# A change to a kernel

A Trainium2 kernel in raw Bass. Each change is traced through the code before it is run; then its result is given, and at the end why.

## The inputs

From the reference program:

~~~python
kernel_name = 'mk_macaron_d2_jaxref_r8_8a33c1'
~~~

The reference program's inputs, by name, type and shape:

~~~text
L0_attn_x: float32 [4, 512, 128]
L0_attn_in_proj_w: float32 [512, 128]
L0_attn_conv_w: float32 [256, 1, 4]
L0_attn_conv_b: float32 [256]
L0_attn_x_proj_w: float32 [33, 256]
L0_attn_dt_proj_w: float32 [256, 1]
L0_attn_dt_proj_b: float32 [256]
L0_attn_A_log: float32 [256, 16]
L0_attn_D: float32 [256]
L0_attn_out_proj_w: float32 [128, 256]
L0_ffn_w1_w: float32 [512, 128]
L0_ffn_w1_s: float32 [512]
L0_ffn_w2_w: float32 [512, 128]
L0_ffn_w2_s: float32 [512]
L0_ffn_h1_w: float32 [512, 512]
L0_ffn_h1_s: float32 [512]
L0_ffn_h2_w: float32 [512, 512]
L0_ffn_h2_s: float32 [512]
L0_ffn_w3_w: float32 [128, 512]
L0_ffn_w3_s: float32 [128]
L1_attn_Wq: float32 [128, 1024]
L1_attn_bq: float32 [1024]
L1_attn_Wkv: float32 [128, 256]
L1_attn_bkv: float32 [256]
L1_attn_Wo: float32 [1024, 128]
L1_ffn_gate_w: float32 [64, 128]
L1_ffn_gate_bias: float32 [64]
L1_ffn_Wg: float32 [64, 88, 128]
L1_ffn_Wu: float32 [64, 88, 128]
L1_ffn_Wd: float32 [64, 128, 88]
L1_ffn_Sg: float32 [176, 128]
L1_ffn_Su: float32 [176, 128]
L1_ffn_Sd: float32 [128, 176]
~~~

## The kernel

This version passes the check below. Parts that the changes do not touch are left out, as marked.

~~~python
from contextlib import ExitStack
import numpy as np
import concourse.bass as bass
from concourse import mybir
P = 128
T = 512
NB = 4
NT = T * NB
HID = 512
HC = HID // P
DS = 16
MC = 2
HEADS = 8
E, I = 64, 88
NG = 8
CH = E * I // P
PAIRS = CH // 2
DU_DVE = 2
NTT = NT // P
EPS = 1e-5
MASKED = 1e30
GONE = -3e38
F32 = mybir.dt.float32
F32R = mybir.dt.float32r
ACT = mybir.ActivationFunctionType
ALU = mybir.AluOpType
AX = mybir.AxisListType.X
C_W1, C_W2, C_H1, C_H2, C_W3 = 0, 4, 8, 12, 16
C_CONV, C_CB, C_DTW, C_DTB, C_D = 17, 25, 27, 29, 31
C_ALOG, C_BQ, C_BK, C_EPS = 33, 65, 73, 74
NCOL = 75
R_GB, R_BV, NROW = 0, 64, 192
K_ID, K_MASK, K_PE, K_TIE, K_ID64, K_ID32, NCONST = 0, 128, 256, 768, 832, 896, 928
W_G, W_U, W_H1, W_H2, W_3, NW = 0, 512, 1024, 3072, 5120, 5632
M_IN, M_X, M_OUT, NM = 0, 512, 578, 834
A_Q, A_K, A_V, A_O, NA = 0, 1024, 1152, 1280, 2304
S_R, S_G, S_U, NS = 0, 64, 240, 416
def program(nc, d):
    ctx = ExitStack()
    with ctx:
        def keeper(stack):
            return lambda name, shape, dt=F32: stack.enter_context(nc.sbuf_tensor(name, shape, dt))
        def sem(name):
            return ctx.enter_context(nc.semaphore(name))
        sb = keeper(ctx)
        x = sb("x", [P, NT])
        with ExitStack() as s:
            m_h = keeper(s)("m_h", [P, 4, T])
            m_hc = keeper(s)("m_hc", [P, 4, T])
        xn_hi = sb("xn_hi", [P, NT], F32R)
        xn_lo = sb("xn_lo", [P, NT], F32R)
        ln_c = sb("ln_c", [P, NT])
        ln_t = sb("ln_t", [P, NT])
        cols = sb("cols", [P, NCOL])
        rows = sb("rows", [P, NROW])
        const = sb("const", [P, NCONST])
        mean_w = sb("mean_w", [P, P])
        rstd = sb("rstd", [P, NTT])
        unused = sb("unused", [P, 1])
        w3_half = sb("w3_half", [P, 1])
        neg_a = sb("neg_a", [P, MC * DS])
        with ExitStack() as layer:
            lb = keeper(layer)
            wh, wl = lb("wh", [P, NW], F32R), lb("wl", [P, NW], F32R)
            with ExitStack() as s:
                fb = keeper(s)
                w_raw = fb("w_raw", [P, NW])
                f_s = fb("f_s", [P, HC, T])
                f_h = fb("f_h", [P, HC, T])
                hid_hi = fb("hid_hi", [P, 3, HC, T], F32R)
                hid_lo = fb("hid_lo", [P, 3, HC, T], F32R)
            with ExitStack() as s:
                fb = keeper(s)
                m_raw = fb("m_raw", [P, 2 * T])
                dt_b = m_raw[:, :].rearrange("p (m t) -> p m t", m=MC)
                mh, ml = fb("mh", [P, NM], F32R), fb("ml", [P, NM], F32R)
                dtw_hi = fb("dtw_hi", [P, MC, P], F32R)
                dtw_lo = fb("dtw_lo", [P, MC, P], F32R)
                sel_bc = fb("sel_bc", [P, 2 * DS, P], F32R)
                bc = fb("bc", [P, NT], F32R)
                xc = fb("xc", [P, MC, NT])
                sz = fb("sz", [P, MC, NT])
                dt = fb("dt", [P, MC, NT])
                du = fb("du", [P, MC, NT])
                g_hi = fb("g_hi", [P, MC, T], F32R)
                g_lo = fb("g_lo", [P, MC, T], F32R)
                m_y = fb("m_y", [P, MC, T])
                m_c = fb("m_c", [P, 2, T])
                m_db = ln_c[:, :].rearrange("p (k t) -> p k t", k=4)
                m_da = ln_t[:, :].rearrange("p (k t) -> p k t", k=4)
        with ExitStack() as layer:
            lb = keeper(layer)
            ah, al = lb("ah", [P, NA], F32R), lb("al", [P, NA], F32R)
            sh, sl = lb("sh", [P, NS], F32R), lb("sl", [P, NS], F32R)
# ... lines 95 to 105 stand in the diff
                r_t = fb("r_t", [P, NTT * E])
                r_u = fb("r_u", [P, NTT * E])
                r_small = fb("r_small", [P, 4, NTT * NG])
                rw_cat = fb("rw_cat", [P, NTT, 2, E])
                e_s = fb("e_s", [P, 4, T])
                e_p = fb("e_p", [P, 2, T])
                e_h = fb("e_h", [P, 4, T])
                e_hi = fb("e_hi", [P, 4, T], F32R)
                e_lo = fb("e_lo", [P, 4, T], F32R)
            with ExitStack() as s:
                fb = keeper(s)
                xb_hi, xb_lo = fb("xb_hi", [P, T], F32R), fb("xb_lo", [P, T], F32R)
                k_hi, k_lo = fb("k_hi", [P, T], F32R), fb("k_lo", [P, T], F32R)
                v_hi, v_lo = fb("v_hi", [P, 4, P], F32R), fb("v_lo", [P, 4, P], F32R)
                kv32 = fb("kv32", [P, 2, T])
                q32 = fb("q32", [P, 2, T])
                q_hi, q_lo = fb("q_hi", [P, 2, T], F32R), fb("q_lo", [P, 2, T], F32R)
                p32 = fb("p32", [P, 4, T])
                pt_hi, pt_lo = fb("pt_hi", [P, 3, T], F32R), fb("pt_lo", [P, 3, T], F32R)
                o_hi, o_lo = fb("o_hi", [P, 2, T], F32R), fb("o_lo", [P, 2, T], F32R)
                o32 = fb("o32", [P, T])
                k_add = fb("k_add", [P, T])
                st = fb("st", [P, 2, 3, 4])
                maskr, idr = fb("maskr", [P, P], F32R), fb("idr", [P, P], F32R)
        ps = ctx.enter_context(nc.psum_tensor("ps", [P, 8, T], F32))
        ident = const[:, K_ID:K_ID + P]
        loaded = sem("loaded")
        ffn_in = [sem(f"ffn_in{k}") for k in range(3)]
        ones_set = sem("ones_set")
        w_split = sem("w_split")
        w_hi_c = sem("w_hi_c")
        w_split_c = sem("w_split_c")
        stored = sem("stored")
        phase_end = sem("phase_end")
        a_in, a_hi, a_lo = sem("a_in"), sem("a_hi"), sem("a_lo")
        class Signals:
            def __init__(self, sems, base):
                self.sems, self.base = sems, base
            def __getitem__(self, name):
                return self.sems[name]
            def __call__(self, name, n):
                return self.sems[name], self.base[name] + n
        def group(tag, counts, runs):
            sems = {n: sem(f"{tag}_{n}") for n in counts}
            primed.extend(sems.values())
            return [Signals(sems, {n: 1 + k * c for n, c in counts.items()}) for k in range(runs)]
        primed, primed_all = [], sem("primed_all")
        TILES = 2 * NB + CH * NB
        ROUTE_STEPS = 25
        LN = group("ln", dict.fromkeys("mean centred squared var dev inv diag spread normed xn_hi xn_lo".split(), NB), 6)
        F1, F2 = group("ffn", {"gate": 4 * NB, "up": 4 * NB, "silu": 4 * NB, "hidden": 4 * NB, "mid": 8 * NB, "gelu": 8 * NB,
                               "hid_hi": 12 * NB, "hid_lo": 12 * NB, "out": NB, "x_new": NB}, 2)
        E1, E2 = group("moe", {"raw_in0": 32 * PAIRS, "raw_in1": 32 * PAIRS, "small_in": 32, "small_hi": 2, "small_lo": 2,
                               "logits": 2, "scores": 2, "route": ROUTE_STEPS, "routed": 2, "rw_t": 4, "rwt": 4,
                               "spread": CH * NB, "w_hi": 2 * CH, "w_lo": 2 * CH, "x_new": NB}
                       | dict.fromkeys("gate up silu gated weighted h_hi h_lo down".split(), TILES), 2)
        M, = group("mix", dict.fromkeys((
            "raw_in w_hi w_lo dt_w sel_set inproj zproj biased conv xc sz xc_hi xc_lo bcdt "
            "bc_hi bc_lo v nabs e ln dt du du_pool b_spread c_spread da db h c_copy hc y_sum ylin "
            "gated g_hi g_lo out x_new aexp bc_zero dt_b").split(), 0), 1)
        A, = group("att", dict.fromkeys((
            "mask k_add xb_hi xb_lo kp vp k32 k_hi k_lo v32 v_hi v_lo qp q32 q_hi q_lo s "
            "min p inv pn pt pt_hi pt_lo o o32 o_hi o_lo y x_new").split(), 0), 1)
        block = ctx.enter_context(nc.Block())
        def end_phase(eng):
            eng.drain().then_inc(phase_end, 1)
        def start_phase(eng, k):
            eng.wait_ge(phase_end, 4 * k)
        def cut(b):
            return slice(b * T, (b + 1) * T)
        def mm3(pe, out, w_hi, w_lo, x_hi, x_lo, start, stop):
            pe.matmul(out, w_hi, x_hi, start=start, stop=False, skip_group_check=True)
            pe.matmul(out, w_hi, x_lo, start=False, stop=False, skip_group_check=True)
            return pe.matmul(out, w_lo, x_hi, start=False, stop=stop, skip_group_check=True)
        def split_hi(act, hi, full):
            return act.activation(hi, full, ACT.Identity)
        def split_lo(eng, lo, full, hi):
            return eng.tensor_tensor(lo, full, hi.bitcast(F32), ALU.subtract)
        def ln_pe(pe, L):
            def mean(b):
                pe.matmul(ps[:, b, :], mean_w[:, :], x[:, cut(b)], start=True, stop=True).then_inc(L["mean"], 1)
# ... lines 187 to 243 left out
            def high(b):
                act.wait_ge(*L("normed", b + 1))
                split_hi(act, xn_hi[:, cut(b)], ln_c[:, cut(b)]).then_inc(L["xn_hi"], 1)
            square(0)
            square(1)
            deviation(0)
            square(2)
            deviation(1)
            high(0)
            square(3)
            deviation(2)
            high(1)
            deviation(3)
            high(2)
            high(3)
        def ln_pool(pool, L):
            for b in range(NB):
                pool.wait_ge(*L("xn_hi", b + 1))
                split_lo(pool, xn_lo[:, cut(b)], ln_c[:, cut(b)], xn_hi[:, cut(b)]).then_inc(L["xn_lo"], 1)
        MEAN_BANK, VAR_BANK, SPREAD_BANK = 4, 6, 7
        one_c, one_t, one_r = ln_c[:, 0:T], ln_t[:, 0:T], rstd[:, 0:4]
        def one_mean(pe, L, blk, bank=MEAN_BANK):
            pe.matmul(ps[:, bank, :], mean_w[:, :], x[:, blk], start=True, stop=True).then_inc(L["mean"], 1)
        def one_var(pe, L, b, bank=VAR_BANK):
            pe.wait_ge(*L("squared", b + 1))
            for t in range(4):
                last = pe.matmul(ps[:, bank, t:t + 1], one_t[:, t * P:(t + 1) * P], mean_w[:, 0:1], start=True, stop=True, skip_group_check=True)
            last.then_inc(L["var"], 1)
        def one_spread(pe, L, b, bank=SPREAD_BANK):
            pe.wait_ge(*L("diag", b + 1))
            pe.matmul(ps[:, bank, :], mean_w[:, :], one_t, start=True, stop=True).then_inc(L["spread"], 1)
        def one_centre(dve, L, b, blk, bank=MEAN_BANK):
            dve.wait_ge(*L("mean", b + 1))
            dve.wait_ge(*L("xn_lo", b))
            dve.tensor_tensor(one_c, x[:, blk], ps[:, bank, :], ALU.subtract).then_inc(L["centred"], 1)
        def one_diagonal(dve, L, b):
            dve.wait_ge(*L("dev", b + 1))
            dve.reciprocal(one_r, one_r).then_inc(L["inv"], 1)
            dve.wait_ge(*L("inv", b + 1))
            dve.scalar_tensor_tensor(one_t.rearrange("p (t n) -> p t n", t=4), ident.unsqueeze(1).broadcast_to([P, 4, P]),
                                     float(P), one_r.unsqueeze(2).broadcast_to([P, 4, P]), ALU.mult, ALU.mult).then_inc(L["diag"], 1)
        def one_normalise(dve, L, b, bank=SPREAD_BANK):
            dve.wait_ge(*L("spread", b + 1))
            dve.tensor_tensor(one_c, one_c, ps[:, bank, :], ALU.mult).then_inc(L["normed"], 1)
        def one_square(act, L, b):
            act.wait_ge(*L("centred", b + 1))
            act.activation(one_t, one_c, ACT.Square).then_inc(L["squared"], 1)
        def one_deviation(act, L, b, bank=VAR_BANK):
            act.wait_ge(*L("var", b + 1))
            act.activation(one_r, ps[:, bank, 0:4], ACT.Sqrt, bias=cols[:, C_EPS:C_EPS + 1]).then_inc(L["dev"], 1)
        def one_high(act, L, b, blk):
            act.wait_ge(*L("normed", b + 1))
            act.wait_ge(primed_all, 1)
            split_hi(act, xn_hi[:, blk], one_c).then_inc(L["xn_hi"], 1)
        def one_low(pool, L, b, blk):
            pool.wait_ge(*L("xn_hi", b + 1))
            split_lo(pool, xn_lo[:, blk], one_c, xn_hi[:, blk]).then_inc(L["xn_lo"], 1)
        LAST = NB - 1
        def last_dve(dve, L):
            one_centre(dve, L, LAST, cut(LAST))
            one_diagonal(dve, L, LAST)
            one_normalise(dve, L, LAST)
        def last_act(act, L):
            one_square(act, L, LAST)
            one_deviation(act, L, LAST)
            one_high(act, L, LAST, cut(LAST))
        def ffn_blocks(eng, block_):
            block_(0, cut(0), None)
            with eng.Fori(1, NB) as i:
                block_(i, bass.ds(i * T, T), bass.ds((i - 1) * T, T))
        def ffn_pe(pe, S, L, N):
            def block_(i, blk, before):
                pe.wait_ge(*L("xn_lo", i + 1))
                for o in range(HC):
                    g = slice(W_G + o * P, W_G + (o + 1) * P)
                    u = slice(W_U + o * P, W_U + (o + 1) * P)
                    if o == 3:
                        pe.wait_ge(*S("x_new", i))
                    mm3(pe, ps[:, o, :], wh[:, g], wl[:, g], xn_hi[:, blk], xn_lo[:, blk], True, True).then_inc(S["gate"], 1)
                    mm3(pe, ps[:, 4 + o, :], wh[:, u], wl[:, u], xn_hi[:, blk], xn_lo[:, blk], True, True).then_inc(S["up"], 1)
# ... lines 324 to 331 stand in the diff
                            if k == 0:
# ... lines 333 to 338 stand in the diff
                            if before is not None and layer_ == 1 and k == 0 and o == 3:
                                pe.wait_ge(*N("normed", i))
                            w = slice(w0 + k * HID + o * P, w0 + k * HID + (o + 1) * P)
                            last = mm3(pe, ps[:, bank + o, :], wh[:, w], wl[:, w], hid_hi[:, layer_, k, :],
                                       hid_lo[:, layer_, k, :], k == 0, k == HC - 1)
                            if k == HC - 1:
                                last.then_inc(S["mid"], 1)
                for k in range(HC):
                    pe.wait_ge(*S("hid_lo", 12 * i + 8 + k + 1))
                    w = slice(W_3 + k * P, W_3 + (k + 1) * P)
                    last = mm3(pe, ps[:, 3, :], wh[:, w], wl[:, w], hid_hi[:, 2, k, :], hid_lo[:, 2, k, :], k == 0, k == HC - 1)
                last.then_inc(S["out"], 1)
            banks_free(pe, L)
            ffn_blocks(pe, block_)
        def ffn_act(act, S, N):
            def block_(i, blk, before):
                for o in range(HC):
                    act.wait_ge(*S("gate", 4 * i + o + 1))
                    act.activation(f_s[:, o, :], ps[:, o, :], ACT.Silu, scale=cols[:, C_W1 + o:C_W1 + o + 1]).then_inc(S["silu"], 1)
                if before is not None:
                    one_square(act, N, i - 1)
                    one_deviation(act, N, i - 1)
                act.activation(unused[:, :], cols[:, 0:1], ACT.Gelu)
                for layer_, (c0, bank) in enumerate(((C_H1, 0), (C_H2, 4))):
                    for o in range(HC):
                        act.wait_ge(*S("mid", 8 * i + 4 * layer_ + o + 1))
                        act.wait_ge(*S("hid_lo", 12 * i + 4 * layer_ + o + 1))
                        act.activation(f_h[:, o, :], ps[:, bank + o, :], ACT.Gelu, scale=cols[:, c0 + o:c0 + o + 1]).then_inc(S["gelu"], 1)
                    if before is not None and layer_ == 0:
                        one_high(act, N, i - 1, before)
                act.activation(unused[:, :], cols[:, 0:1], ACT.Silu)
            ffn_blocks(act, block_)
        def ffn_dve(dve, S, N):
            def split(i, layer_, o):
                q = 4 * layer_ + o
                dve.tensor_copy(hid_hi[:, layer_, o, :], f_h[:, o, :]).then_inc(S["hid_hi"], 1)
                dve.wait_ge(*S("hid_hi", 12 * i + q + 1))
                split_lo(dve, hid_lo[:, layer_, o, :], f_h[:, o, :], hid_hi[:, layer_, o, :]).then_inc(S["hid_lo"], 1)
            def block_(i, blk, before):
                for o in range(HC):
                    dve.wait_ge(*S("up", 4 * i + o + 1))
                    dve.wait_ge(*S("silu", 4 * i + o + 1))
                    dve.scalar_tensor_tensor(f_h[:, o, :], ps[:, 4 + o, :], cols[:, C_W2 + o:C_W2 + o + 1], f_s[:, o, :],
                                             ALU.mult, ALU.mult).then_inc(S["hidden"], 1)
                    dve.wait_ge(*S("hidden", 4 * i + o + 1))
                    split(i, 0, o)
                    if before is not None and o == 0:
                        one_centre(dve, N, i - 1, before)
                if before is not None:
                    one_diagonal(dve, N, i - 1)
                    one_normalise(dve, N, i - 1)
                for layer_ in (1, 2):
                    for o in range(HC):
                        dve.wait_ge(*S("gelu", 8 * i + 4 * (layer_ - 1) + o + 1))
                        split(i, layer_, o)
                dve.wait_ge(*S("out", i + 1))
                dve.scalar_tensor_tensor(x[:, blk], ps[:, 3, :], w3_half[:, :], x[:, blk], ALU.mult, ALU.add).then_inc(S["x_new"], 1)
            ffn_blocks(dve, block_)
        def ffn_pool(pool, N):
            with pool.Fori(0, NB - 1) as i:
                one_low(pool, N, i, bass.ds(i * T, T))
        ITEMS, HEAD = DS * MC, 8
        DEEP = 4
        def after(eng, name, n):
            if not isinstance(n, int) or n > 0:
                eng.wait_ge(*M(name, n))
        def scan_blocks(eng, item, finish):
            for q in range(HEAD):
                item(0, cut(0), q, False)
            with eng.Fori(0, NB - 1) as i:
                blk, following = bass.ds(i * T, T), bass.ds((i + 1) * T, T)
                for q in range(HEAD, ITEMS):
                    item(i, blk, q, False)
                for q in range(HEAD):
                    item(i + 1, following, q, False)
                    finish(i, blk, q)
            for q in range(HEAD, ITEMS):
                item(NB - 1, cut(NB - 1), q, True)
            for q in range(HEAD):
                finish(NB - 1, cut(NB - 1), q)
        def mix_pe(pe, L):
# ... lines 420 to 440 left out
            one_spread(pe, L, LAST)
# ... lines 442 to 639 left out
        def moe_pe(pe, S, L, last_block):
# ... lines 641 to 645 left out
            for t in range(NTT):
                if last_block and t == 4:
                    one_var(pe, L, LAST)
                if last_block and t == 8:
                    one_spread(pe, L, LAST)
# ... lines 651 to 669 left out
            def shared_gate_up(t):
                c, b = t // NB, t % NB
                g = slice(S_G + c * I, S_G + (c + 1) * I)
                u = slice(S_U + c * I, S_U + (c + 1) * I)
                gate_up(t, sh[:, g], sl[:, g], sh[:, u], sl[:, u], b, I)
            def shared_down(t):
                c, b = t // NB, t % NB
                down(t, sd_h[:, c, :], sd_l[:, c, :], b, c == 0, False, I)
# ... lines 678 to 722 left out
        def moe_act(act, S):
            act.wait_ge(*S("small_in", 32))
            act.activation(sh[:, :], s_raw[:, :], ACT.Identity).then_inc(S["small_hi"], 1)
            act.activation(sd_h[:, :, :], sd_raw[:, :, :], ACT.Identity).then_inc(S["small_hi"], 1)
        def moe_act_tiles(act, S, attention):
# ... lines 728 to 743 left out
            def high(t, buf, rows_):
                act.wait_ge(*S("gated" if rows_ == I else "weighted", t + 1))
# ... lines 746 to 750 left out
            for t in range(SHARED):
                silu(t, t % 4, I)
                if t:
                    high(t - 1, (t - 1) % 4, I)
# ... lines 755 to 757 left out
            high(SHARED - 1, 3, I)
# ... lines 759 to 779 left out
        def moe_pool(pool, S):
            pool.wait_ge(*S("small_hi", 1))
            split_lo(pool, sl[:, :], s_raw[:, :], sh[:, :]).then_inc(S["small_lo"], 1)
            pool.wait_ge(*S("small_hi", 2))
            split_lo(pool, sd_l[:, :, :], sd_raw[:, :, :], sd_h[:, :, :]).then_inc(S["small_lo"], 1)
        def moe_pool_tiles(pool, S, attention):
# ... lines 786 to 796 left out
            for t in range(SHARED):
                low(t, t % 4, I)
# ... lines 799 to 815 left out
        def moe_dve(dve, S):
            def shared_gate(t):
# ... lines 818 to 821 left out
                dve.tensor_tensor(e_h[0:I, t % 4, :], e_s[0:I, t % 4, :], ps[0:I, 5, :], ALU.mult).then_inc(S["gated"], 1)
# ... lines 823 to 905 left out
        def moe_load_small(sp, S):
            sp.dma_start(s_raw[:, :], d["l1_small"]).then_inc(S["small_in"], 16)
            sp.dma_start(sd_raw[:, :, :], d["sd"]).then_inc(S["small_in"], 16)
        def moe_load(sp, S):
            def chunk(i, c):
                sp.dma_start(e_raw[:, c, 0:3, :], d["experts"][bass.ds(2 * i + c, 1)].rearrange("a p k n -> p (a k) n"))\
                    .then_inc(S[f"raw_in{c}"], 16)
                sp.dma_start(e_raw[:, c, 3, :], d["pick"][bass.ds(2 * i + c, 1)].rearrange("a p n -> p (a n)"))\
# ... lines 914 to 916 left out
            with sp.Fori(0, PAIRS - 1) as i:
                for c in range(2):
                    sp.wait_ge(*S("w_lo", 4 * i + 2 * c + 2))
# ... lines 920 to 1137 left out
                        dve.tensor_scalar(p32[:, r, 0:n], p32[:, r, 0:n], st[:, h % 2, 2, r:r + 1], None, ALU.mult).then_inc(A["pn"], 1)
            def heads(i, last):
                blk = bass.ds(i * T, T) if not last else cut(i)
                for h in range(HEADS):
                    if h:
                        minima(i, h)
                    normalise(i, h)
                    if h < HEADS - 2:
                        q_full(i, h + 2)
                    elif h == HEADS - 2 and not last:
                        k_full(i + 1)
                    elif not last:
                        q_full(i + 1, 0)
                    for unit, (_, part, n, _) in enumerate(PT_UNITS):
                        dve.wait_ge(*A("pt_hi", 3 * (8 * i + h) + unit + 1))
                        split_lo(dve, pt_lo[:, part, 0:n], pt_psum(unit), pt_hi[:, part, 0:n]).then_inc(A["pt_lo"], 1)
                if not last:
                    v_full(i + 1)
                    q_full(i + 1, 1)
                    minima(i + 1, 0)
                dve.wait_ge(*A("y", 8 * i + 8))
                dve.tensor_tensor(x[:, blk], x[:, blk], ps[:, 7, :], ALU.add).then_inc(A["x_new"], 1)
            k_full(0)
            q_full(0, 0, True)
            v_full(0)
            q_full(0, 1, True)
            minima(0, 0)
            with dve.Fori(0, NB - 1) as i:
                heads(i, False)
            heads(NB - 1, True)
        def att_pool(pool):
            def k_low(i):
                pool.wait_ge(*A("k_hi", i + 1))
                split_lo(pool, k_lo[:, :], kv32[:, 0, :], k_hi[:, :]).then_inc(A["k_lo"], 1)
            def v_low(i):
                pool.wait_ge(*A("v_hi", i + 1))
                split_lo(pool, v_lo[:, :, :].rearrange("p t n -> p (t n)"), kv32[:, 1, :],
                         v_hi[:, :, :].rearrange("p t n -> p (t n)")).then_inc(A["v_lo"], 1)
            def q_low(i, h):
                pool.wait_ge(*A("q_hi", 8 * i + h + 1))
                split_lo(pool, q_lo[:, h % 2, :], q32[:, h % 2, :], q_hi[:, h % 2, :]).then_inc(A["q_lo"], 1)
            def o_low(i, h):
                pool.wait_ge(*A("o_hi", 8 * i + h + 1))
                split_lo(pool, o_lo[:, h % 2, :], o32[:, :], o_hi[:, h % 2, :]).then_inc(A["o_lo"], 1)
            def heads(i, last):
                for h in range(HEADS):
                    if h:
                        o_low(i, h - 1)
                    if h < HEADS - 2:
                        q_low(i, h + 2)
                    elif h == HEADS - 1 and not last:
                        k_low(i + 1)
                        q_low(i + 1, 0)
                    if h == 1 and not last:
                        pool.wait_ge(*A("vp", i + 1))
                        pool.tensor_copy(xb_hi[:, :], xn_hi[:, bass.ds((i + 1) * T, T)].bitcast(F32)).then_inc(A["xb_hi"], 1)
                    if h == 3 and not last:
                        pool.tensor_copy(xb_lo[:, :], xn_lo[:, bass.ds((i + 1) * T, T)].bitcast(F32)).then_inc(A["xb_lo"], 1)
                o_low(i, HEADS - 1)
                if not last:
                    v_low(i + 1)
                    q_low(i + 1, 1)
            k_low(0)
            q_low(0, 0)
            v_low(0)
            q_low(0, 1)
            with pool.Fori(0, NB - 1) as i:
                heads(i, False)
            heads(NB - 1, True)
        FFN_CUTS = (W_G, W_H1, W_H2, NW)
        @block.sync
        def _(sp):
            sp.dma_start(x[:, 0:T], d["x"][:, 0:T]).then_inc(loaded, 16)
            sp.dma_start(x[:, T:NT], d["x"][:, T:NT]).then_inc(loaded, 16)
            sp.dma_start(cols[:, :], d["cols"]).then_inc(loaded, 16)
            for k in range(3):
                w = slice(FFN_CUTS[k], FFN_CUTS[k + 1])
                sp.dma_start(w_raw[:, w], d["ffn"][:, w]).then_inc(ffn_in[k], 16)
            sp.dma_start(const[:, :], d["const"]).then_inc(loaded, 16)
            sp.dma_start(rows[:, :], d["rows"]).then_inc(loaded, 16)
# ... lines 1218 to 1225 stand in the diff
            moe_load_small(sp, E2)
            moe_load(sp, E2)
            start_phase(sp, 6)
            sp.dma_start(d["out"], x[:, :]).then_inc(stored, 16)
            sp.wait_ge(stored, 16)
        @block.tensor
        def _(pe):
            pe.wait_ge(primed_all, 1)
            pe.wait_ge(ones_set, 1)
            pe.wait_ge(loaded, 80)
            ln_pe(pe, LN[0])
            pe.wait_ge(w_split, 4)
            ffn_pe(pe, F1, LN[0], LN[1])
            end_phase(pe)
            start_phase(pe, 1)
            mix_pe(pe, LN[1])
            end_phase(pe)
            start_phase(pe, 2)
            ln_pe(pe, LN[2])
            ffn_pe(pe, F2, LN[2], LN[3])
            end_phase(pe)
            start_phase(pe, 3)
            moe_pe(pe, E1, LN[3], True)
            end_phase(pe)
            start_phase(pe, 4)
            ln_pe(pe, LN[4])
            att_pe(pe, LN[4])
            end_phase(pe)
            start_phase(pe, 5)
            ln_pe(pe, LN[5])
            moe_pe(pe, E2, LN[5], False)
            end_phase(pe)
        @block.scalar
        def _(act):
            act.wait_ge(primed_all, 1)
            act.wait_ge(loaded, 80)
            act.wait_ge(ones_set, 3)
            ln_act(act, LN[0])
            act.wait_ge(ffn_in[2], 16)
            split_hi(act, wh[:, W_H2:NW], w_raw[:, W_H2:NW]).then_inc(w_hi_c, 1)
            ffn_act(act, F1, LN[1])
            end_phase(act)
            start_phase(act, 1)
            one_square(act, LN[1], LAST)
            one_deviation(act, LN[1], LAST)
            one_high(act, LN[1], LAST, cut(LAST))
            mix_act(act)
            end_phase(act)
            start_phase(act, 2)
            ln_act(act, LN[2])
            ffn_act(act, F2, LN[3])
            end_phase(act)
            start_phase(act, 3)
            moe_act(act, E1)
            last_act(act, LN[3])
            moe_act_tiles(act, E1, True)
            end_phase(act)
            start_phase(act, 4)
            ln_act(act, LN[4])
            att_act(act)
            end_phase(act)
            start_phase(act, 5)
            moe_act(act, E2)
            ln_act(act, LN[5])
            moe_act_tiles(act, E2, False)
            end_phase(act)
        @block.vector
        def _(dve):
            dve.wait_ge(primed_all, 1)
            dve.memset(mean_w[:, :], 1.0 / P).then_inc(ones_set, 1)
            dve.wait_ge(loaded, 80)
            dve.tensor_scalar(w3_half[:, :], cols[:, C_W3:C_W3 + 1], 0.5, None, ALU.mult).then_inc(ones_set, 1)
            dve.memset(cols[:, C_EPS:C_EPS + 1], EPS).then_inc(ones_set, 1)
            dve.wait_ge(ones_set, 3)
            for k in range(2):
                w = slice(FFN_CUTS[k], FFN_CUTS[k + 1])
                dve.wait_ge(ffn_in[k], 16)
                dve.tensor_copy(wh[:, w], w_raw[:, w]).then_inc(w_split, 1)
                dve.wait_ge(w_split, 2 * k + 1)
                split_lo(dve, wl[:, w], w_raw[:, w], wh[:, w]).then_inc(w_split, 1)
# ... lines 1306 to 1318 left out
            moe_dve(dve, E1)
# ... lines 1320 to 1329 left out
        def _(pool):
# ... lines 1331 to 1353 left out
            moe_pool(pool, E1)
            one_low(pool, LN[3], LAST, cut(LAST))
            moe_pool_tiles(pool, E1, True)
# ... lines 1357 to 1366 left out
def constants():
# ... lines 1368 to 1378 left out
    expert = np.arange(E * I) // I
    pick = (p[:, None] % E == expert[None, :]).astype(np.float32)
    return k, np.ascontiguousarray(pick.reshape(P, CH, P).transpose(1, 0, 2))
def kernel(**a):
# ... lines 1383 to 1390 left out
    arrays = {
# ... lines 1392 to 1397 left out
        "sd": a[r + "Sd"].T.reshape(2, I, P).transpose(1, 0, 2),
# ... lines 1399 to 1417 left out
~~~

## The check

Each version is built for the chip and then run in the instruction-level simulator with its race detector on. The run must end, and the outputs must be finite and agree with the reference within bounds. A version can fail by a data race, a semaphore race, a deadlock, NaN or inf, wrong values, a read of memory that it has not written, or a refusal by the build. The simulator fills memory that was never written with NaN and refuses most reads of bytes that still belong to an earlier tile.

## Change 1, to the kernel above

~~~diff
--- before.py
+++ after.py
@@ -95,11 +95,11 @@
             sd_h, sd_l = lb("sd_h", [I, 2, P], F32R), lb("sd_l", [I, 2, P], F32R)
             with ExitStack() as s:
                 fb = keeper(s)
-                s_raw = fb("s_raw", [P, NS])
-                sd_raw = fb("sd_raw", [I, 2, P])
                 a_raw = fb("a_raw", [P, NA])
                 e_raw = fb("e_raw", [P, 2, 4, P])
                 eh, el = fb("eh", [P, 2, 4, P], F32R), fb("el", [P, 2, 3, P], F32R)
+                s_raw = fb("s_raw", [P, NS])
+                sd_raw = fb("sd_raw", [I, 2, P])
                 rwt = fb("rwt", [P, NT], F32R)
                 r_s = fb("r_s", [P, NTT, E])
                 r_c = fb("r_c", [P, NTT, E])
@@ -324,8 +324,6 @@
                 for layer_, (w0, bank) in enumerate(((W_H1, 0), (W_H2, 4))):
                     if S is F1 and layer_ == 1:
                         pe.wait_ge(w_split_c, 1)
-                    if before is not None and layer_ == 1:
-                        one_spread(pe, N, i - 1)
                     for k in range(HC):
                         pe.wait_ge(*S("hid_lo", 12 * i + 4 * layer_ + k + 1))
                         if before is not None and layer_ == 0:
@@ -333,6 +331,8 @@
                                 one_mean(pe, N, before)
                             if k == 2:
                                 one_var(pe, N, i - 1)
+                            if k == 3:
+                                one_spread(pe, N, i - 1)
                         for o in range(HC):
                             if layer_ == 0 and k == 0:
                                 pe.wait_ge(*S("silu", 4 * i + o + 1))
@@ -1218,8 +1218,9 @@
             sp.wait_ge(primed_all, 1)
             sp.wait_ge(w_split, 4)
             sp.dma_start(m_raw[:, 0:NM], d["mixer"]).then_inc(M["raw_in"], 16)
+            start_phase(sp, 2)
+            moe_load_small(sp, E1)
             start_phase(sp, 3)
-            moe_load_small(sp, E1)
             sp.dma_start(a_raw[:, :], d["attn"]).then_inc(a_in, 16)
             moe_load(sp, E1)
             start_phase(sp, 5)
~~~

### Trace

1. Hunks.
- Hunk 1 moves the allocation of `s_raw` and `sd_raw` behind `a_raw`, `e_raw`, `eh`, `el`. This changes SBUF addresses inside the second `layer` scope.
- Hunks 2 and 3 move `one_spread(pe, N, i - 1)` from before layer 1 to layer 0, k == 3. This touches bank 7, `one_t` and the semaphores `diag`, `spread`, `hid_lo`, `up`.
- Hunk 4 issues `moe_load_small(sp, E1)` after `start_phase(sp, 2)` instead of 3. This touches `s_raw`, `sd_raw`, `small_in` and `phase_end`.

2. Can the moved spread deadlock? `one_spread` waits `L("diag", b + 1)`. On DVE, `one_diagonal` follows the four `split(i, 0, o)`, so it comes after `hid_lo` 12i+4, the value PE waits for at k == 3. The diagonal needs `dev`, which needs `var`, and PE issues `one_var` at k == 2. ACT runs `one_deviation` before its Gelus, so it needs no `mid`. For i=1, PE waits `hid_lo` 16, then `diag` 1, and both arrive. For i=2 the values are 28 and 2, and for i=3 they are 40 and 3. There is no cycle.

3. Is bank 7 free at the new place? It holds `up` for o=3, read by the DVE `scalar_tensor_tensor` on `ps[:, 4 + o, :]`. That read precedes `split(i, 0, 3)` behind the `hidden` wait. PE's `wait_ge(*S("hid_lo", 12 * i + 4 * layer_ + k + 1))` at k=3 therefore covers it.
The next writer of bank 7 is layer 1, o=3, behind `pe.wait_ge(*N("normed", i))`, unchanged. Layer 0 accumulates in banks 0 to 3. The Trainium skill's page "PSUM — Partial Sum Buffer" states that `first_mm` clears bits only in its own bank, so the open groups keep their sums.

4. Hunk 4 and the semaphore. `start_phase(sp, 2)` waits for `phase_end` 8, the end of the mixer. `small_in` was primed before `sp.wait_ge(primed_all, 1)`. It goes 1 → 33, and `moe_act` waits `S("small_in", 32)`, which is 33, the full count of both DMAs. E2's load stays far later, so the count is unambiguous.

5. The question is what the DMA writes over. It now runs during the second FFN, which uses `wh`, `wl`, `f_s`, `f_h`, `hid_hi` and `hid_lo`. Both `layer` scopes open after `neg_a` with the earlier scope closed, so they start at one base B. `dt_b` as a view of `m_raw` shows the same reuse of space.

6. First-scope offsets, in bytes per partition from B (NW = 5632, times 4 = 22528):
- `wh` 0–22528
- `wl` 22528–45056
- `w_raw` 45056–67584
- `f_s` 67584–75776
- `f_h` 75776–83968
- `hid_hi` and `hid_lo` beyond that

7. Second-scope offsets:
- `ah`, `al`: 2 × 9216 → 18432
- `sh`, `sl`: 2 × 1664 → 21760
- `sd_h`, `sd_l`: 2 × 1024 → 23808

Before the change `s_raw` sat at 23808, inside `wl`. After the change:
- `a_raw` 9216 → 33024
- `e_raw` 4096 → 37120
- `eh` 4096 → 41216
- `el` is `[P, 2, 3, P]`, 3072 → 44288

So `s_raw` covers 44288–45952 and `sd_raw` covers 45952–46976. All sizes are multiples of 128, so padding does not shift them.

8. Does `s_raw` clear `wl`? `wl` ends at 45056, and 44288 is 768 bytes short of that. The overlap is 192 columns, `wl[:, 5440:5632]`. With `W_3` = 5120, k=2 reads 5376–5504 and k=3 reads 5504–5632. `sd_raw` and the rest of `s_raw` lie in `w_raw`, whose printed readers belong to the first phase. The 192 columns of `wl` are live.

9. Follow it. `ffn_pe(pe, F2, ...)` runs after `start_phase(pe, 2)`. In every block it reads `wl[:, w]` with `w = slice(W_3 + k * P, W_3 + (k + 1) * P)` in the third matmul of `mm3`. No printed line refills `wl` for F2; `w_split_c` is waited only `if S is F1`. SP issues `dma_start(s_raw[:, :], d["l1_small"])` at the same `phase_end` 8. PE never waits on `small_in` in that phase, and SP waits on no F2 signal. The write and the reads are unordered on every schedule.
The DMA is issued long before block 0 reaches `W_3`, since `ln_pe` and most of the block come first. The matmul then reads bytes named `wl` that were last written as `s_raw`.

10. Remaining places. The total space is unchanged by a reordering. `a_raw` now starts at 23808 and is still loaded after `start_phase(sp, 3)`, when the FFN has drained. The second-scope tensors are otherwise first touched in phase 3 or later.

11. Weighing. The spread move closes on `hid_lo` 12i+4 and `normed`. The early load overlaps the last 768 bytes of `wl` with no semaphore between it and the F2 matmuls. Corrupted low halves would give wrong values only at the end of the run. The first event is PE's read at i=0, k=2 of bytes the DMA wrote without ordering. A refusal as another tensor's bytes is the nearby alternative, but the unordered write and read exist on every schedule. The forecast is a data race between the `s_raw` DMA and the `wl` read.

Verdict before the run: it fails with a data race (chance of passing: 6 in 100).

### Result

The version failed with a data race.

~~~text
RaceCondition: Single-core race (core 0)
READ(wl) without proper synchronization with prior op WRITE(s_raw) that updates moe_small_in to 17, but this READ only waited on moe_small_in >= 0. The prior op is SDMA packets on HWDGE queue of SP (qSPDynamicHW) engines 0,1,2,3,4,5,6,7,8,9,10,11,12,13,14,15 (#9 on engine 0).
Prior Instruction I-64 :  SP DMACopy wait:S[phase_end]>=8 out=[dt.float32@s_raw_set:[[416, 128], [1, 416]]] in=[dt.float32@in_l1_small_set:[[416, 128], [1, 416]]] queue=qSPDynamicHW mode=Copy oob_is_err=True cce_op=AluOpType.bypass single_packet=False ant_dge_precooked=True  update:S[moe_small_in]+=16
Current Instruction I-1280 :  PE Matmult out=[dt.float32@ps_set+1536:[[4096, 128], [1, 512]]] in=[dt.float32r@hid_hi_set+5120:[[6144, 128], [1, 512]], dt.float32r@wl_set+5376:[[5632, 128], [1, 128]]] start_tensor_calc=False stop_tensor_calc=False tile_size=(128, 128) tile_position=(0, 0) 
~~~

## Trying a fix

Steps 8 and 9 found this fault: I-64 writes `s_raw` after `phase_end` 8 while PE's I-1280 reads `wl` at column 5376, k=2. The repair must put both early tensors past `wl`; allocating them after `rwt` keeps the early load.

~~~diff
--- before.py
+++ after.py
@@ -99,7 +99,7 @@
                 e_raw = fb("e_raw", [P, 2, 4, P])
                 eh, el = fb("eh", [P, 2, 4, P], F32R), fb("el", [P, 2, 3, P], F32R)
+                rwt = fb("rwt", [P, NT], F32R)
                 s_raw = fb("s_raw", [P, NS])
                 sd_raw = fb("sd_raw", [I, 2, P])
-                rwt = fb("rwt", [P, NT], F32R)
                 r_s = fb("r_s", [P, NTT, E])
                 r_c = fb("r_c", [P, NTT, E])
~~~

`rwt` takes 8192 bytes, so `s_raw` covers 52480–54144 and `sd_raw` 54144–55168, both inside `w_raw` at 45056–67584 and clear of `wl` and `f_s`. The mixer's tensors there are finished at `phase_end` 8. `rwt` now overlaps the tail of `wl`, but it likely stays untouched until phase 3. The space total and counts are unchanged. The remaining risk is a fault of the moved spread or of left-out lines; it looks small. Chance of passing: 93 in 100.

The patched version passed the check.

The pass confirms that the early loads no longer meet live `wl` bytes. It was not run on a chip. The patch cures the fault and gives up no part of the change; the moved `one_spread` was not tested alone. "must put both early tensors past `wl`" is too strict: `sd_raw`, at 45952, was already past it, and holding the load until phase 3 would also order it, at the price of the early load. That `rwt` stays untouched until phase 3 was a guess at left-out lines, and that the mixer's tensors are finished at `phase_end` 8 rests partly on such lines too.

## Why change 1 failed

The rule comes from the code: closed `ExitStack` scopes give their addresses to the next scope, so a load must wait until all the bytes it overwrites are dead.

Before the change `s_raw` lay wholly inside `wl`, and `start_phase(sp, 3)` held its load until the second FFN had drained.

A chip would be harmed too (not run): `l1_small` values replace 192 live columns of `wl`, which no printed line refills.

The trace in hindsight. Step 8 decided it: "44288 is 768 bytes short" and the 192 columns recount correctly, and steps 9 and 11 named the unordered read at k=2.

Step 2 is false as semaphore values: "PE waits `hid_lo` 16, then `diag` 1". With the `Signals` base they are 17 and 6 in F1, 65 and 14 in F2. Its pairs 28 and 2, 40 and 3 also omit the base: they are 29 and 7, 41 and 8 in F1, and 77 and 15, 89 and 16 in F2. The no-cycle conclusion stands.

Step 4's priming, step 9's "never waits" and step 10's "first touched" rested partly on left-out lines. Step 5's common base was inferred, and `dt_b`, a plain view of `m_raw`, does not show reuse between closed scopes. The run bore out the alias, the primed 1 and the missing wait, and reported a race, not a refused read. No second fault showed; the patched version keeps the moved `one_spread`.

To carry over. When a DMA load moves to an earlier phase and its destination shares addresses with tensors of a closed scope, add up the byte offsets of both scopes. Check that the whole destination range misses all bytes still read or written once the load can start, or that a wait holds the load until their last use.
